# A change to a kernel

A Trainium2 kernel in raw Bass. Each change is traced through the code before it is run; then its result is given, and at the end why.

## The inputs

The reference program's inputs, by name, type and shape:

~~~text
x: float32 [3125, 256]
src: int32 [53125]
dst: int32 [53125]
edge_weight: float32 [53125]
L0_gnn_weight_l: float32 [256, 256]
L0_gnn_bias_l: float32 [256]
L0_gnn_weight_r: float32 [256, 256]
L0_gnn_bias_r: float32 [256]
L0_ffn_gate_w: float32 [256, 8]
L0_ffn_gate_b: float32 [8]
L0_ffn_w1: float32 [8, 256, 1024]
L0_ffn_b1: float32 [8, 1024]
L0_ffn_w2: float32 [8, 1024, 256]
L0_ffn_b2: float32 [8, 256]
~~~

## The kernel

This version passes the check below. Parts that the changes do not touch are left out, as marked.

~~~python
import concourse.bass as bass
from concourse import mybir
from contextlib import ExitStack
P = 128
N_NODES, D, F_HID, N_EXP = 3125, 256, 1024, 8
N_EDGES = 53125
KD = D // P
KF = F_HID // P
NB = -(-N_NODES // P)
LAST = N_NODES - (NB - 1) * P
EP = 125
EC = N_EDGES // EP
SC = 5
CC = EC // SC
UN = 5
NG = NB // UN
PIECE = CC // NG
HALVES = ((0, (PIECE + 1) // 2), ((PIECE + 1) // 2, PIECE))
CAP = 512
NJ = CAP // P
REC = 6
ROUNDS = -(-EP * CC // CAP)
LW = NB * REC
SLOTS = 489
ROWS_E = 512
NT = ROWS_E // P
ROW = 2 * D + 2
EPS = 1e-5
FLT_MAX = 3.4028234663852886e38
FAR = 65536.0
assert EP * EC == N_EDGES and SC * CC == EC and NG * PIECE == CC and NG * UN == NB
def graph_moe(nc, x, src, dst, edge_weight, weight_l, bias_l, weight_r, bias_r,
# ... lines 33 to 35 left out
    ALU = mybir.AluOpType
    ACT = mybir.ActivationFunctionType
    AX = mybir.AxisListType
    ctx = ExitStack()
    def sb(name, shape, dt):
        return ctx.enter_context(nc.sbuf_tensor(name, shape, dt))
    def pb(name, shape, dt=f32):
        return ctx.enter_context(nc.psum_tensor(name, shape, dt))
    def sem(name):
        return ctx.enter_context(nc.semaphore(name))
    with ctx:
        ident = sb("ident", [P, P], f32)
        before = sb("before", [EP, EP], bf16)
# ... lines 49 to 53 left out
        iota_node = sb("iota_node", [P, P], f32)
# ... lines 55 to 75 left out
        acc = sb("acc", [P, NB, D], f32)
        early = sb("early", [P, 2 * NB * D], f32)
        parts = {}
        def place(name, at, words, rows=P):
            parts[name] = (at, at + words)
            assert at + words <= 2 * NB * D
            return early[0:rows, at:at + words]
        xT = place("xT", 0, NB * D).rearrange("p (n d) -> p n d", d=D)
        h_sb = place("h", NB * D, NB * D).rearrange("p (n d) -> p n d", d=D)
        hot = place("hot", NB * D, UN * NJ * P).rearrange("p (n m) -> p n m", m=P)
# ... lines 86 to 91 left out
        moments = sb("moments", [P, NB, 2], f32)
        rstd = sb("rstd", [P, NB, 1], f32)
        moments2 = sb("moments2", [P, UN, 2], f32)
        rstd2 = sb("rstd2", [P, UN, 1], f32)
        xn = sb("xn", [P, UN, D], f32)
        xt = sb("xt", [P, UN, D], f32)
# ... lines 98 to 103 left out
        e_bits = landed[0:EP, 0:4 * EC].bitcast(i32).rearrange("p (i c) -> p i c", i=4)
        w_rest = landed[0:EP, 4 * EC:5 * EC]
        rank_top = sb("rank_top", [EP, 1], f32)
        rank_max = sb("rank_max", [1, 1], i32)
        blk = sb("blk", [EP, EC], f32)
        rec = sb("rec", [EP, EC, REC], bf16)
        in_blk = sb("in_blk", [EP, NB * CC], bf16)
        count = sb("count", [EP, NB * CC], f32)
        total = sb("total", [EP, NB], bf16)
        rank = sb("rank", [EP, EC], f32)
        t_dst = sb("t_dst", [P, (SC + 1) * NB * NJ], u32)
        tmp_dst = sb("tmp_dst", [P, NJ, NB], f32)
        t_src = sb("t_src", [P, (SC + 1) * NB * NJ], f32)
        t_w = sb("t_w", [P, (SC + 1) * NB * NJ], f32)
# ... lines 118 to 128 left out
        ps_sort = pb("ps_sort", [P, 4, 512])
        def b(i):
            return ps_sort[:, i, :] if i < 4 else bank[i - 4][:, :]
        TP, HL = (0, 1, 0, 1, 0), (4, 5, 6, 4, 5)
        AG = (4, 5, 6, 4, 5)
        UP, DOWN = (2, 3, 4, 2, 3, 4, 2, 3), (5, 6, 7, 5)
        LG = b(2)[:, 0:UN * N_EXP].rearrange("p (u e) -> p u e", e=N_EXP)
        POS = b(3)[:, 0:UN * N_EXP].rearrange("p (u e) -> p u e", e=N_EXP)
        def used(banks, u):
            n = len(banks)
            return next(v for v in range(n + u - 1, -1, -1) if banks[v % n] == banks[u]) + 1
        names = ("const passed consts2 edges_in w_in x_in x_ready bits_ready parts_ready wparts_ready total_ready base_ready "
                 "var_ready std_ready xn_ready tp_ready xt_ready hp_ready h_evac h_stored mom_ready norm_ready block_ready row_ready xr_ready tail_ready "
                 "blk_ready rank_ready sort_used sort_done table_ready idx_ready hot_ready agg_done "
                 "acc_added zeroed x2_ready x1_copied tp2_ready xt2_ready lg_ready lmax_ready exp_ready "
                 "hote_ready pos_ready slot_ready drow_free dispatched x1_out "
                 "xs_free tpe_ready xte_ready hl_ready relu_done y_ready y_read z_ready z_free b1_in b1_t b1_ready "
                 "top_ready top_t max_ready").split()
        S = {n: sem(n) for n in names}
        S["fetch"] = [sem(f"fetch{u}") for u in range(UN)]
        R = {n: sem("more_" + n) for n in ("rank_ready row_ready sort_used sort_done table_ready idx_ready hot_ready "
# ... lines 150 to 155 left out
        s_out = [sem(f"out_tile{t}") for t in range(NT)]
        def after(eng, semaphore, value):
            eng.wait_ge(semaphore, value)
            eng.sem_inc(S["passed"], 1)
        def record_rows(eng, s, g, c0, c1):
            return eng.tensor_tensor(
                at_blk[:, c0:c1, :].rearrange("p c (b i) -> p c b i", i=REC),
                in_blk[:, :].rearrange("p (b c) -> p c b", c=CC)[:, bass.ds(g * PIECE + c0, c1 - c0), :, None]
                .broadcast_to([EP, c1 - c0, NB, REC]),
                rec[:, bass.ds(s * CC + g * PIECE + c0, c1 - c0), None, :].broadcast_to([EP, c1 - c0, NB, REC]),
                ALU.mult)
        def more_rounds(eng, free, body):
            eng.wait_ge(S["max_ready"], 1)
            largest = eng.value_load(rank_max[0:1, 0:1], min_val=0, max_val=EP * CC)
            with eng.If(largest > CAP):
                for name, n in free:
                    eng.sem_inc(R[name], n)
                with eng.Fori(1, ROUNDS) as r:
                    with eng.If(largest > r * CAP):
                        with eng.Fori(0, SC) as s:
                            k = (r - 1) * SC + s
                            body(s, k)
                            eng.wait_ge(R["swept"], k + 1)
                            eng.sem_inc(S["passed"], 1)
        block = ctx.enter_context(nc.Block())
        @block.sync
        def _(sp):
            e_view = "(p c) -> p c"
            sp.dma_start(e_src[:, :], src.rearrange(e_view, c=EC)).then_inc(S["edges_in"], 16)
            sp.dma_start(e_dst[:, :], dst.rearrange(e_view, c=EC)).then_inc(S["edges_in"], 16)
            sp.dma_start(e_w[:, :], edge_weight.rearrange(e_view, c=EC)).then_inc(S["edges_in"], 16)
            sp.wait_ge(S["consts2"], 1)
            for g in range(NG):
                n = UN if g < NG - 1 else UN - 1
                sp.dma_start(acc[:, g * UN:g * UN + n, :], x[g * UN * P:(g * UN + n) * P, :].rearrange(
                    "(n p) d -> p n d", p=P)).then_inc(s_x[g], 16)
            sp.dma_start(acc[0:LAST, NB - 1, :], x[(NB - 1) * P:N_NODES, :]).then_inc(s_x[NG - 1], 16)
            for g in range(NG):
                sp.wait_ge(s_x[g], 16 if g < NG - 1 else 32)
                sp.sem_inc(S["x_ready"], 1)
            with sp.Fori(0, NG) as g:
                sp.wait_ge(S["h_evac"], g * UN + 2 * UN)
                sp.dma_start(h_rows[bass.ds(g * (UN * P), UN * P), :].rearrange("(n p) d -> p n d", p=P),
                             h_sb[:, bass.ds(g * UN, UN), :]).then_inc(S["h_stored"], 16)
            sp.wait_ge(S["zeroed"], 1)
            sp.dma_start(dispatch.rearrange("(n p) w -> p n w", p=P),
                         zero_row[:, None, :].broadcast_to([P, N_EXP * NT, ROW])).then_inc(S["dispatched"], 16)
            sp.wait_ge(S["table_ready"], SC)
            sp.wait_ge(S["max_ready"], 1)
            sp.wait_ge(S["tail_ready"], 1)
            for e in range(2):
                sp.dma_start(w1_sb[:, e, :, :], w1[e].rearrange("(k p) f -> p k f", p=P)).then_inc(s_w[e], 16)
                sp.dma_start(w2_sb[:, e, :, :], w2[e].rearrange("(f p) d -> p f d", p=P)).then_inc(s_w[e], 16)
            sp.wait_ge(S["acc_added"], SC * NB + UN)
            sp.dma_start(out[0:(NB - 1) * P, :].rearrange("(n p) d -> p n d", p=P), acc[:, 0:NB - 1, :]
                         ).then_inc(S["x1_out"], 16)
            sp.dma_start(out[(NB - 1) * P:N_NODES, :], acc[0:LAST, NB - 1, :]).then_inc(S["x1_out"], 16)
            def load_rows(e, s):
                sp.wait_ge(S["xs_free"], e + 1)
                sp.dma_start(xs[:, s, :, :], dispatch[bass.ds(e * ROWS_E, ROWS_E), :].rearrange(
                    "(t p) w -> p t w", p=P)).then_inc(s_xs[s], 16)
            sp.wait_ge(S["drow_free"], NG + 1)
            load_rows(0, 0)
            with sp.Fori(0, (N_EXP - 2) // 2) as q:
# ... lines 220 to 229 left out
        def _(pool):
# ... lines 231 to 268 left out
            pool.drain()
            pool.tensor_tensor(rec[:, :, 5], w_rest, rec[:, :, 4], ALU.subtract
                               ).then_inc(S["wparts_ready"], 1)
            def normalize(g):
                pool.wait_ge(S["norm_ready"], g + 1)
                for u in range(UN):
                    t = g * UN + u
                    pool.wait_ge(S["tp_ready"], t + 1)
                    pool.tensor_scalar(xn[:, u, :], acc[:, t, :], moments[:, t, 0:1], rstd[:, t, :],
                                       ALU.subtract, ALU.mult).then_inc(S["xn_ready"], 1)
            def rows(g):
                for c0, c1 in HALVES:
                    after(pool, S["sort_used"], 2 * g + (1 if c0 == 0 else 2))
                    record_rows(pool, 0, g, c0, c1).then_inc(S["row_ready"], 1)
            for g in range(NG):
                normalize(g)
            pool.wait_ge(S["block_ready"], 1)
            pool.wait_ge(S["parts_ready"], 1)
            with pool.Fori(0, NG) as g:
                rows(g)
            def gathers(Q, n):
                for u in range(UN):
                    after(pool, Q["idx_ready"], n * UN + (u + 1))
                    for j in range(NJ):
                        pool.indirect_dma_start(
                            fetched[:, u * NJ + j, :], None, h_rows,
                            bass.IndirectOffsetOnAxis(ap=idx[:, u, j:j + 1], axis=0)).then_inc(Q["fetch"][u], 16)
            def scatters(g):
                for u in range(UN):
                    after(pool, S["slot_ready"], g + 1)
                    pool.indirect_dma_start(
                        dispatch, bass.IndirectOffsetOnAxis(ap=slot[:, u:u + 1], axis=0), drow[:, u, :], None,
                        bounds_check=N_EXP * ROWS_E - 1, oob_is_err=False).then_inc(s_disp[u], 16)
                for u in range(UN):
                    after(pool, s_disp[u], (g + 1) * 16)
                pool.sem_inc(S["drow_free"], 1)
# ... lines 305 to 307 left out
            def more(s, k):
                with pool.Fori(0, NG) as g:
                    gathers(R, k * NG + g)
# ... lines 311 to 331 left out
        def _(act):
# ... lines 333 to 343 left out
            act.sem_inc(S["xt_ready"], UN)
            act.sem_inc(S["h_evac"], UN)
# ... lines 346 to 351 left out
            act.wait_ge(S["b1_t"], 1)
            act.activation(b1_cols[:, :], b(7)[:, 0:N_EXP * KF], ACT.Copy).then_inc(S["b1_ready"], 1)
            def root(i, dev):
                act.wait_ge(S["var_ready"], i + 1)
                act.activation(dev, dev, ACT.Sqrt).then_inc(S["std_ready"], 1)
            def turned_out(g):
                for u in range(UN):
                    act.wait_ge(S["tp_ready"], g * UN + (UN + u + 1))
                    act.wait_ge(S["hp_ready"], g * UN + (u + 1))
                    act.activation(xt[:, u, :], b(TP[u])[:, 0:D], ACT.Copy).then_inc(S["xt_ready"], 1)
            def h_out(g):
                for u in range(UN):
                    act.wait_ge(S["hp_ready"], g * UN + (UN + u + 1))
                    act.activation(h_sb[:, g * UN + u, :], b(HL[u])[:, 0:D], ACT.Copy
                                   ).then_inc(S["h_evac"], 1)
            def keep(g):
                act.activation(xT[:, bass.ds(g * UN, UN), :], xt[:, :, :], ACT.Copy)
                act.drain()
            root(0, rstd[:, 0:UN, :])
            with act.Fori(0, NG - 1) as g:
                turned_out(g)
                root(g + 1, rstd[:, bass.ds(g * UN + UN, UN), :])
                h_out(g)
                keep(g)
            turned_out(NG - 1)
            h_out(NG - 1)
            keep(NG - 1)
            def copy_idx(Q, at, n, u):
                act.wait_ge(Q["agg_done"], n * UN + (u + 1))
                act.activation(idx[:, u, :], t_dst[:, bass.ds(at * (UN * NJ) + u * NJ, NJ)], ACT.Copy
                               ).then_inc(Q["idx_ready"], 1)
            with act.Fori(0, SC - 1) as s:
                act.wait_ge(S["table_ready"], s + 1)
                with act.Fori(0, NG) as g:
                    for u in range(UN):
                        copy_idx(S, s * NG + g, s * NG + g, u)
            def route(g):
                act.wait_ge(S["drow_free"], g + 1)
                for u in range(UN):
                    act.wait_ge(S["acc_added"], g * UN + ((SC - 1) * NB + UN + u + 1))
                    act.activation(drow[:, u, 0:D], acc[:, g * UN + u, :], ACT.Copy).then_inc(S["x1_copied"], 1)
                root(g + NG, rstd2[:, :, :])
                for u in range(UN):
                    act.wait_ge(S["tp2_ready"], g * UN + (u + 1))
                    act.wait_ge(S["lg_ready"], g + 1)
                    act.activation(xt[:, u, :], b(TP[u])[:, 0:D], ACT.Copy).then_inc(S["xt2_ready"], 1)
                act.wait_ge(S["lmax_ready"], g + 1)
                act.activation(sm[:, 1, :, :], sm[:, 0, :, :], ACT.Exp).then_inc(S["exp_ready"], 1)
            def more(s, k):
                act.wait_ge(R["table_ready"], k + 1)
                with act.Fori(0, NG) as g:
                    for u in range(UN):
                        copy_idx(R, g + SC * NG, k * NG + g, u)
            def own_rows(g):
                for u in range(UN):
                    act.wait_ge(S["lg_ready"], g + 1)
                    act.activation(xr[:, u, :], xT[:, g * UN + u, :], ACT.Copy).then_inc(S["xr_ready"], 1)
            more_rounds(act, (), more)
            own_rows(0)
            for u in range(UN):
                copy_idx(S, (SC - 1) * NG, (SC - 1) * NG, u)
            with act.Fori(0, NG - 1) as g:
                for u in range(UN):
# ... lines 415 to 419 left out
            with act.Fori(0, N_EXP // 2) as q:
                for s in range(2):
                    for k in range(KD):
                        act.wait_ge(S["tpe_ready"], 4 * q + (2 * s + k + 1))
                        act.activation(xnT[:, s, k, :], b(k), ACT.Copy).then_inc(S["xte_ready"], 1)
                    for f in range(KF):
                        act.wait_ge(S["hl_ready"], 16 * q + (8 * s + f + 1))
# ... lines 427 to 430 left out
        def _(pe):
            pe.sem_inc(S["agg_done"], UN)
            pe.sem_inc(S["tp_ready"], UN)
            pe.sem_inc(S["hp_ready"], UN)
            pe.sem_inc(S["sort_used"], 2)
# ... lines 436 to 439 left out
                         ).then_inc(S["b1_t"], 1)
            pe.wait_ge(S["w_in"], 96)
            pe.wait_ge(S["b1_ready"], 1)
            with pe.Fori(0, NG) as g:
                for u in range(UN):
                    pe.wait_ge(S["xn_ready"], g * UN + (u + 1))
                    pe.wait_ge(S["xt_ready"], g * UN + used(TP, u))
                    for k in range(KD):
                        last = pe.transpose(b(TP[u])[:, k * P:(k + 1) * P], xn[:, u, k * P:(k + 1) * P], ident[:, :])
                    last.then_inc(S["tp_ready"], 1)
                for u in range(UN):
                    pe.wait_ge(S["xt_ready"], g * UN + (UN + u + 1))
                    pe.wait_ge(S["h_evac"], g * UN + used(HL, u))
                    for k in range(KD):
                        last = pe.matmul(b(HL[u])[:, 0:D], lhsT=xt[:, u, k * P:(k + 1) * P],
                                         rhs=wlr[:, k, 0:D], start=(k == 0), stop=(k == KD - 1))
                    last.then_inc(S["hp_ready"], 1)
            def base(s):
                pe.wait_ge(S["total_ready"], s + 1)
                pe.matmul(b(7)[0:EP, 0:NB], lhsT=before[:, :], rhs=total[:, :], start=True, stop=True
                          ).then_inc(S["base_ready"], 1)
            def open_sort():
                for j in range(NJ):
                    pe.matmul(ps_sort[:, j, 0:LW], lhsT=zero_bf[0:EP, 0:P], rhs=zero_bf[0:EP, 0:LW],
                              start=True, stop=False)
            def close_sort(Q):
                for j in range(NJ):
                    last = pe.matmul(ps_sort[:, j, 0:LW], lhsT=zero_bf[0:EP, 0:P], rhs=zero_bf[0:EP, 0:LW],
                                     start=False, stop=True)
                last.then_inc(Q["sort_done"], 1)
            def sort_piece(Q, m):
                for i, (c0, c1) in enumerate(HALVES):
                    pe.wait_ge(Q["row_ready"], 2 * m + (i + 1))
                    for c in range(c0, c1):
                        pe.wait_ge(Q["rank_ready"], m * PIECE + (c + 1))
                        for j in range(NJ):
                            last = pe.matmul(ps_sort[:, j, 0:LW], lhsT=at_rank[:, c, j * P:(j + 1) * P],
                                             rhs=at_blk[:, c, :], start=False, stop=False)
                    last.then_inc(Q["sort_used"], 1)
            def aggregate(Q, n, us=range(UN), own=False):
                for u in us:
                    pe.wait_ge(Q["acc_added"], n * UN + used(AG, u))
                    if own:
                        pe.wait_ge(S["xr_ready"], (n - (SC - 1) * NG) * UN + (u + 1))
                        for k in range(KD):
                            pe.matmul(b(AG[u])[:, 0:D], lhsT=xr[:, u, k * P:(k + 1) * P],
                                      rhs=wlr[:, k, D:2 * D], start=(k == 0), stop=False)
                        for i in range(2):
                            pe.matmul(b(AG[u])[:, 0:D], lhsT=ones_row[:, :], rhs=bias[:, i, :],
                                      start=False, stop=False)
                    pe.wait_ge(Q["fetch"][u], n * (16 * NJ) + 16 * NJ)
                    pe.wait_ge(Q["hot_ready"], n * (UN * NJ) + (u + 1) * NJ)
                    for j in range(NJ):
                        last = pe.matmul(b(AG[u])[:, 0:D], lhsT=hot[:, u * NJ + j, :],
                                         rhs=fetched[:, u * NJ + j, :],
                                         start=(j == 0 and not own), stop=(j == NJ - 1))
                    last.then_inc(Q["agg_done"], 1)
            base(0)
            open_sort()
            with pe.Fori(0, NG) as g:
                sort_piece(S, g)
            close_sort(S)
            with pe.Fori(0, SC - 1) as s:
                aggregate(S, s * NG, range(0, 2))
                base(s + 1)
                aggregate(S, s * NG, range(2, UN))
                pe.wait_ge(S["table_ready"], s + 1)
                open_sort()
                sort_piece(S, (s + 1) * NG)
                with pe.Fori(1, NG - 1) as g:
                    sort_piece(S, (s + 1) * NG + g)
                    aggregate(S, s * NG + g)
                sort_piece(S, (s + 1) * NG + (NG - 1))
                close_sort(S)
                aggregate(S, s * NG + (NG - 1))
            pe.wait_ge(S["top_ready"], 1)
            pe.transpose(b(7)[0:1, 0:EP], rank_top[:, :], ident[0:EP, 0:EP]).then_inc(S["top_t"], 1)
            def more(s, k):
                open_sort()
                with pe.Fori(0, NG) as g:
                    sort_piece(R, k * NG + g)
                close_sort(R)
                with pe.Fori(0, NG) as g:
                    aggregate(R, k * NG + g)
            more_rounds(pe, (("agg_done", UN), ("sort_used", 2)), more)
            def route(g):
                for u in range(UN):
                    pe.wait_ge(S["x2_ready"], g * UN + (u + 1))
                    pe.wait_ge(S["xt2_ready"], g * UN + used(TP, u))
                    for k in range(KD):
                        last = pe.transpose(b(TP[u])[:, k * P:(k + 1) * P],
                                            drow[:, u, D + k * P:D + (k + 1) * P], ident[:, :])
                    last.then_inc(S["tp2_ready"], 1)
                for u in range(UN):
                    pe.wait_ge(S["xt2_ready"], g * UN + (UN + u + 1))
                    for k in range(KD):
                        pe.matmul(LG[:, u, :], lhsT=xt[:, u, k * P:(k + 1) * P], rhs=gw[:, k, :],
                                  start=(k == 0), stop=False)
                    last = pe.matmul(LG[:, u, :], lhsT=ones_row[:, :], rhs=gb[:, :], start=False, stop=True)
                last.then_inc(S["lg_ready"], 1)
                pe.wait_ge(S["hote_ready"], g + 1)
                for u in range(UN):
                    pe.matmul(POS[:, u, :], lhsT=ones[:, :], rhs=hot_sum[:, :], start=True, stop=False)
                    for v in range(u):
                        pe.matmul(POS[:, u, :], lhsT=ones[:, :], rhs=hot_e[:, v, :], start=False, stop=False)
                    last = pe.matmul(POS[:, u, :], lhsT=upto[:, :], rhs=hot_e[:, u, :], start=False, stop=True)
                last.then_inc(S["pos_ready"], 1)
            pe.wait_ge(S["top_ready"], 1)
            pe.transpose(b(7)[0:1, 0:EP], rank_top[:, :], ident[0:EP, 0:EP]).then_inc(S["top_t"], 1)
            def more(s, k):
                open_sort()
                with pe.Fori(0, NG) as g:
                    sort_piece(R, k * NG + g)
                close_sort(R)
                with pe.Fori(0, NG) as g:
                    aggregate(R, k * NG + g)
            more_rounds(pe, (("agg_done", UN), ("sort_used", 1)), more)
            with pe.Fori(0, NG) as g:
                aggregate(S, g + (SC - 1) * NG, own=True)
                route(g)
            def turn_rows(e, s):
                pe.wait_ge(s_xs[s], 8 * (e - s) + 16)
                pe.wait_ge(S["xte_ready"], 2 * e + 2)
                for k in range(KD):
                    for t in range(NT):
                        last = pe.transpose(b(k)[:, t * P:(t + 1) * P], xs[:, s, t, D + k * P:D + (k + 1) * P],
                                            ident[:, :])
                    last.then_inc(S["tpe_ready"], 1)
            def up(e, s):
                pe.wait_ge(s_w[s], 16 * (e - s) + 32)
                pe.wait_ge(S["xte_ready"], 2 * e + 4)
                for f in range(KF):
                    pe.wait_ge(S["relu_done"], 8 * e + used(UP, f))
                    for k in range(KD):
                        last = pe.matmul(b(UP[f])[:, 0:SLOTS], lhsT=w1_sb[:, s, k, f * P:(f + 1) * P],
                                         rhs=xnT[:, s, k, 0:SLOTS], start=(k == 0), stop=(k == KD - 1))
                    last.then_inc(S["hl_ready"], 1)
            def down(e, s):
                pe.wait_ge(S["relu_done"], 8 * e + 2 * KF)
                for t in range(NT):
                    rows = P if t < NT - 1 else SLOTS - (NT - 1) * P
                    pe.wait_ge(S["y_read"], 4 * e + used(DOWN, t))
                    for f in range(KF):
                        last = pe.matmul(b(DOWN[t])[0:rows, 0:D], lhsT=hid[:, s, f, t * P:t * P + rows],
                                         rhs=w2_sb[:, s, f, :], start=(f == 0), stop=(f == KF - 1))
                    last.then_inc(S["y_ready"], 1)
# ... lines 586 to 599 left out
        def _(dve):
            dve.sem_inc(S["acc_added"], UN)
            dve.sem_inc(S["xt2_ready"], UN)
# ... lines 603 to 606 left out
            dve.sem_inc(S["z_free"], 1)
            dve.sem_inc(S["drow_free"], 1)
            dve.memset(zero_bf[:, :], 0.0)
            dve.wait_ge(S["edges_in"], 48)
            for i, (data, op, by) in enumerate(((e_src, ALU.logical_shift_right, 7), (e_src, ALU.bitwise_and, 127),
                                                (e_dst, ALU.logical_shift_right, 4), (e_dst, ALU.bitwise_and, 15))):
                last = dve.tensor_scalar(e_bits[:, i, :], data[:, :], by, None, op)
            last.then_inc(S["bits_ready"], 1)
            dve.wait_ge(S["const"], 1)
            dve.tensor_copy(iota_rank[:, :], iota_i[:, :])
            dve.tensor_scalar(valid[:, :], token1[:, :], float(N_NODES), None, ALU.is_le)
            blkT = in_blk[:, :].rearrange("p (b c) -> p b c", c=CC)
            countT = count[:, :].rearrange("p (b c) -> p b c", c=CC)
            def block_hot(s):
                dve.tensor_tensor(blkT, blk[:, None, bass.ds(s * CC, CC)].broadcast_to([EP, NB, CC]),
                                  iota_block[0:EP, :, None].broadcast_to([EP, NB, CC]), ALU.is_equal)
                dve.drain()
            def running_count(s):
                dve.tensor_tensor_scan(count[:, :], run[:, :], in_blk[:, :], 0.0, ALU.mult, ALU.add)
                dve.drain()
                dve.tensor_copy(total[:, :], countT[:, :, CC - 1]).then_inc(S["total_ready"], 1)
            def place_count(s):
                dve.wait_ge(S["base_ready"], s + 1)
                dve.tensor_tensor(countT, countT, b(7)[0:EP, 0:NB, None].broadcast_to([EP, NB, CC]), ALU.add)
                dve.drain()
                dve.tensor_tensor(count[:, :], count[:, :], in_blk[:, :], ALU.mult)
                dve.drain()
                dve.tensor_reduce(rank[:, bass.ds(s * CC, CC)], count[:, :].rearrange("p (b c) -> p c b", c=CC),
                                  AX.X, ALU.add)
                dve.drain()
            def ranks(s):
                block_hot(s)
                dve.sem_inc(S["block_ready"], 1)
                running_count(s)
                place_count(s)
            def build_piece(Q, s, g, m, rows=True):
                for c0, c1 in HALVES:
                    dve.wait_ge(Q["sort_used"], 2 * m + (1 if c0 == 0 else 2))
                    if rows:
                        record_rows(dve, s, g, c0, c1).then_inc(Q["row_ready"], 1)
                    for c in range(c0, c1):
                        dve.tensor_scalar(at_rank[:, c, :], iota_rank[0:EP, :],
                                          rank[:, bass.ds(s * CC + g * PIECE + c, 1)], None,
                                          ALU.is_equal).then_inc(Q["rank_ready"], 1)
            def take_table(Q, at, k):
                dve.wait_ge(Q["sort_done"], k + 1)
                def part(i):
                    return ps_sort[:, 0:NJ, 0:LW].rearrange("p j (b i) -> p j b i", i=REC)[:, :, :, i]
                def table(t):
                    return t[:, bass.ds(at * (NB * NJ), NB * NJ)].rearrange("p (b j) -> p j b", j=NJ)
                dve.tensor_copy(table(t_src), part(0))
                dve.tensor_copy(table(t_w), part(3))
                dve.tensor_scalar(tmp_dst[:, :, :], part(1), 16.0, None, ALU.mult)
                dve.drain()
                dve.tensor_tensor(table(t_w), table(t_w), part(4), ALU.add)
                dve.tensor_tensor(table(t_dst), tmp_dst[:, :, :], part(2), ALU.add)
                dve.drain()
                dve.tensor_tensor(table(t_w), table(t_w), part(5), ALU.add)
                dve.drain()
                dve.sem_inc(Q["table_ready"], 1)
            def weighted_hot(Q, at_n, n):
                for u in range(UN):
                    dve.wait_ge(Q["agg_done"], n * UN + (u + 1))
                    for j in range(NJ):
                        at = at_n * (UN * NJ) + (u * NJ + j)
                        dve.tensor_scalar(hot[:, u * NJ + j, :], iota_node[:, :], t_src[:, bass.ds(at, 1)],
                                          t_w[:, bass.ds(at, 1)], ALU.is_equal, ALU.mult
                                          ).then_inc(Q["hot_ready"], 1)
            def add_blocks(Q, n, g, us=range(UN)):
                for u in us:
                    dve.wait_ge(Q["agg_done"], n * UN + (UN + u + 1))
                    dve.tensor_tensor(acc[:, g * UN + u, :], acc[:, g * UN + u, :], b(AG[u])[:, 0:D], ALU.add
                                      ).then_inc(Q["acc_added"], 1)
            def spread(i, g, mom, dev):
                for u in range(UN):
                    dve.bn_stats(stats[:, u, :], acc[:, g * UN + u, :])
                dve.drain()
                for u in range(UN):
                    dve.bn_aggr(mom[:, u, :], stats[:, u, :])
                dve.drain()
                dve.tensor_scalar(dev, mom[:, :, 1:2], EPS, None, ALU.add).then_inc(S["var_ready"], 1)
                dve.wait_ge(S["std_ready"], i + 1)
                dve.reciprocal(dev, dev)
                dve.drain()
            for g in range(NG):
                dve.wait_ge(S["x_ready"], g + 1)
                own = slice(g * UN, g * UN + UN)
                spread(g, g, moments[:, own, :], rstd[:, own, :])
                dve.sem_inc(S["norm_ready"], 1)
            dve.wait_ge(S["parts_ready"], 1)
            ranks(0)
            with dve.Fori(0, NG) as g:
                build_piece(S, 0, g, g, rows=False)
            take_table(S, 0, 0)
            dve.wait_ge(S["h_stored"], NG * 16)
            with dve.Fori(0, SC - 1) as s:
                n0 = s * NG
                weighted_hot(S, n0, n0)
                block_hot(s + 1)
                running_count(s + 1)
                add_blocks(S, n0, 0, range(0, 2))
                place_count(s + 1)
                add_blocks(S, n0, 0, range(2, UN))
                build_piece(S, s + 1, 0, n0 + NG)
                with dve.Fori(1, NG - 1) as g:
                    weighted_hot(S, n0 + g, n0 + g)
                    build_piece(S, s + 1, g, n0 + NG + g)
                    add_blocks(S, n0 + g, g)
                weighted_hot(S, n0 + (NG - 1), n0 + (NG - 1))
                build_piece(S, s + 1, NG - 1, n0 + (2 * NG - 1))
                take_table(S, s + 1, s + 1)
                add_blocks(S, n0 + (NG - 1), NG - 1)
            dve.tensor_reduce(rank_top[:, :], rank[:, :], AX.X, ALU.max).then_inc(S["top_ready"], 1)
            dve.wait_ge(S["top_t"], 1)
            dve.tensor_reduce(rank_max[:, :], b(7)[0:1, 0:EP], AX.X, ALU.max).then_inc(S["max_ready"], 1)
            def more(s, k):
                with dve.If(s == 0):
                    dve.tensor_scalar(rank[:, :], rank[:, :], float(-CAP), None, ALU.add)
                    dve.drain()
                block_hot(s)
                with dve.Fori(0, NG) as g:
                    build_piece(R, s, g, k * NG + g)
                take_table(R, SC, k)
                with dve.Fori(0, NG) as g:
                    weighted_hot(R, g + SC * NG, k * NG + g)
                    add_blocks(R, k * NG + g, g)
                dve.drain()
                dve.sem_inc(R["swept"], 1)
            more_rounds(dve, (("acc_added", UN),), more)
            dve.sem_inc(S["tail_ready"], 1)
            def smv(i):
                return sm[:, i, :, :]
            def wide(ap):
                return ap[:, :, None].broadcast_to([P, UN, N_EXP])
            rev5 = rev[:, None, :].broadcast_to([P, UN, N_EXP])
            MAXL, SUM, RCP, PRB, TOP, PLACE, OVER, AT = (sc1[:, i, :] for i in range(8))
            with dve.Fori(0, NG) as g:
                n = g + (SC - 1) * NG
                weighted_hot(S, n, n)
                add_blocks(S, n, g)
                dve.drain()
                after(dve, S["drow_free"], g + 1)
                spread(g + NG, g, moments2[:, :, :], rstd2[:, :, :])
                for u in range(UN):
                    dve.tensor_scalar(drow[:, u, D:2 * D], acc[:, g * UN + u, :], moments2[:, u, 0:1],
                                      rstd2[:, u, :], ALU.subtract, ALU.mult).then_inc(S["x2_ready"], 1)
                dve.wait_ge(S["lg_ready"], g + 2)
                dve.tensor_reduce(MAXL, LG, AX.X, ALU.max)
                dve.drain()
                dve.tensor_tensor(smv(0), LG, wide(MAXL), ALU.subtract).then_inc(S["lmax_ready"], 1)
                dve.wait_ge(S["exp_ready"], g + 1)
                dve.tensor_reduce(SUM, smv(1), AX.X, ALU.add)
# ... lines 759 to 793 left out
                dve.drain()
                dve.wait_ge(S["x1_copied"], g * UN + UN)
                dve.sem_inc(S["slot_ready"], 1)
            with dve.Fori(0, N_EXP // 2) as q:
                for s in range(2):
                    dve.wait_ge(s_xs[s], 16 * q + 16)
                    dve.wait_ge(S["z_free"], 2 * q + (s + 1))
# ... lines 801 to 827 left out
_INS = ['x', 'src', 'dst', 'edge_weight', 'L0_gnn_weight_l', 'L0_gnn_bias_l', 'L0_gnn_weight_r', 'L0_gnn_bias_r',
        'L0_ffn_gate_w', 'L0_ffn_gate_b', 'L0_ffn_w1', 'L0_ffn_b1', 'L0_ffn_w2', 'L0_ffn_b2']
def kernel(**inputs):
# ... lines 831 to 836 left out
    for name in _INS:
        a = _np.ascontiguousarray(inputs[name])
        arrays[f"in_{name}_dram"] = a
        args.append(nc.dram_tensor(f"in_{name}_dram", a.shape, _mybir.dt.from_np(a.dtype), kind="ExternalInput").ap())
    h_rows = nc.dram_tensor("h_rows", (NB * P, D), _mybir.dt.float32, kind="Internal").ap()
    dispatch = nc.dram_tensor("dispatch", (N_EXP * ROWS_E, ROW), _mybir.dt.float32, kind="Internal").ap()
    out = nc.dram_tensor("out_0_dram", (N_NODES, D), _mybir.dt.float32, kind="ExternalOutput").ap()
# ... lines 844 to 847 left out
~~~

## The check

Each version is built for the chip and then run in the instruction-level simulator with its race detector on. The run must end, and the outputs must be finite and agree with the reference within bounds. A version can fail by a data race, a semaphore race, a deadlock, NaN or inf, wrong values, a read of memory that it has not written, or a refusal by the build. The simulator fills memory that was never written with NaN and refuses most reads of bytes that still belong to an earlier tile.

## Change 1, to the kernel above

~~~diff
--- before.py
+++ after.py
@@ -104,6 +104,8 @@
         e_bits = landed[0:EP, 0:4 * EC].bitcast(i32).rearrange("p (i c) -> p i c", i=4)
         w_rest = landed[0:EP, 4 * EC:5 * EC]
         rank_top = sb("rank_top", [EP, 1], f32)
+        rank_new = sb("rank_new", [1, 1], f32)
+        rank_run = sb("rank_run", [1, 1], f32)
         rank_max = sb("rank_max", [1, 1], i32)
         blk = sb("blk", [EP, EC], f32)
         rec = sb("rec", [EP, EC, REC], bf16)
@@ -129,8 +131,10 @@
         ps_sort = pb("ps_sort", [P, 4, 512])
         def b(i):
             return ps_sort[:, i, :] if i < 4 else bank[i - 4][:, :]
-        TP, HL = (0, 1, 0, 1, 0), (4, 5, 6, 4, 5)
+        HL = (4, 5, 6, 4, 5)
         AG = (4, 5, 6, 4, 5)
+        TP = (7, 7, 7, 7, 7)
+        TP2 = (0, 1, 0, 1, 0)
         UP, DOWN = (2, 3, 4, 2, 3, 4, 2, 3), (5, 6, 7, 5)
         LG = b(2)[:, 0:UN * N_EXP].rearrange("p (u e) -> p u e", e=N_EXP)
         POS = b(3)[:, 0:UN * N_EXP].rearrange("p (u e) -> p u e", e=N_EXP)
@@ -138,7 +142,7 @@
             n = len(banks)
             return next(v for v in range(n + u - 1, -1, -1) if banks[v % n] == banks[u]) + 1
         names = ("const passed consts2 edges_in w_in x_in x_ready bits_ready parts_ready wparts_ready total_ready base_ready "
-                 "var_ready std_ready xn_ready tp_ready xt_ready hp_ready h_evac h_stored mom_ready norm_ready block_ready row_ready xr_ready tail_ready "
+                 "var_ready std_ready xn_ready tp_ready xt_ready hp_ready h_evac h_stored mom_ready calm block_ready row_ready xr_ready tail_ready "
                  "blk_ready rank_ready sort_used sort_done table_ready idx_ready hot_ready agg_done "
                  "acc_added zeroed x2_ready x1_copied tp2_ready xt2_ready lg_ready lmax_ready exp_ready "
                  "hote_ready pos_ready slot_ready drow_free dispatched x1_out "
@@ -165,9 +169,10 @@
                 rec[:, bass.ds(s * CC + g * PIECE + c0, c1 - c0), None, :].broadcast_to([EP, c1 - c0, NB, REC]),
                 ALU.mult)
         def more_rounds(eng, free, body):
-            eng.wait_ge(S["max_ready"], 1)
+            eng.wait_ge(S["max_ready"], SC)
             largest = eng.value_load(rank_max[0:1, 0:1], min_val=0, max_val=EP * CC)
             with eng.If(largest > CAP):
+                eng.wait_ge(S["calm"], 1)
                 for name, n in free:
                     eng.sem_inc(R[name], n)
                 with eng.Fori(1, ROUNDS) as r:
@@ -201,7 +206,7 @@
             sp.dma_start(dispatch.rearrange("(n p) w -> p n w", p=P),
                          zero_row[:, None, :].broadcast_to([P, N_EXP * NT, ROW])).then_inc(S["dispatched"], 16)
             sp.wait_ge(S["table_ready"], SC)
-            sp.wait_ge(S["max_ready"], 1)
+            sp.wait_ge(S["max_ready"], SC)
             sp.wait_ge(S["tail_ready"], 1)
             for e in range(2):
                 sp.dma_start(w1_sb[:, e, :, :], w1[e].rearrange("(k p) f -> p k f", p=P)).then_inc(s_w[e], 16)
@@ -269,19 +274,11 @@
             pool.drain()
             pool.tensor_tensor(rec[:, :, 5], w_rest, rec[:, :, 4], ALU.subtract
                                ).then_inc(S["wparts_ready"], 1)
-            def normalize(g):
-                pool.wait_ge(S["norm_ready"], g + 1)
-                for u in range(UN):
-                    t = g * UN + u
-                    pool.wait_ge(S["tp_ready"], t + 1)
-                    pool.tensor_scalar(xn[:, u, :], acc[:, t, :], moments[:, t, 0:1], rstd[:, t, :],
-                                       ALU.subtract, ALU.mult).then_inc(S["xn_ready"], 1)
             def rows(g):
                 for c0, c1 in HALVES:
                     after(pool, S["sort_used"], 2 * g + (1 if c0 == 0 else 2))
                     record_rows(pool, 0, g, c0, c1).then_inc(S["row_ready"], 1)
-            for g in range(NG):
-                normalize(g)
+            pool.drain()
             pool.wait_ge(S["block_ready"], 1)
             pool.wait_ge(S["parts_ready"], 1)
             with pool.Fori(0, NG) as g:
@@ -354,28 +351,16 @@
             def root(i, dev):
                 act.wait_ge(S["var_ready"], i + 1)
                 act.activation(dev, dev, ACT.Sqrt).then_inc(S["std_ready"], 1)
-            def turned_out(g):
-                for u in range(UN):
-                    act.wait_ge(S["tp_ready"], g * UN + (UN + u + 1))
-                    act.wait_ge(S["hp_ready"], g * UN + (u + 1))
-                    act.activation(xt[:, u, :], b(TP[u])[:, 0:D], ACT.Copy).then_inc(S["xt_ready"], 1)
-            def h_out(g):
-                for u in range(UN):
-                    act.wait_ge(S["hp_ready"], g * UN + (UN + u + 1))
-                    act.activation(h_sb[:, g * UN + u, :], b(HL[u])[:, 0:D], ACT.Copy
-                                   ).then_inc(S["h_evac"], 1)
-            def keep(g):
-                act.activation(xT[:, bass.ds(g * UN, UN), :], xt[:, :, :], ACT.Copy)
-                act.drain()
-            root(0, rstd[:, 0:UN, :])
-            with act.Fori(0, NG - 1) as g:
-                turned_out(g)
-                root(g + 1, rstd[:, bass.ds(g * UN + UN, UN), :])
-                h_out(g)
-                keep(g)
-            turned_out(NG - 1)
-            h_out(NG - 1)
-            keep(NG - 1)
+            for g in range(NG):
+                for v in ((0, 1) if g == 0 else (g + 1,)):
+                    if v < NG:
+                        root(v, rstd[:, v * UN:(v + 1) * UN, :])
+                for t in range(g * UN, (g + 1) * UN):
+                    act.wait_ge(S["tp_ready"], UN + t + 1)
+                    act.activation(xT[:, t, :], b(TP[t % UN])[:, 0:D], ACT.Copy).then_inc(S["xt_ready"], 1)
+                for t in range(g * UN, (g + 1) * UN):
+                    act.wait_ge(S["hp_ready"], UN + t + 1)
+                    act.activation(h_sb[:, t, :], b(HL[t % UN])[:, 0:D], ACT.Copy).then_inc(S["h_evac"], 1)
             def copy_idx(Q, at, n, u):
                 act.wait_ge(Q["agg_done"], n * UN + (u + 1))
                 act.activation(idx[:, u, :], t_dst[:, bass.ds(at * (UN * NJ) + u * NJ, NJ)], ACT.Copy
@@ -394,7 +379,7 @@
                 for u in range(UN):
                     act.wait_ge(S["tp2_ready"], g * UN + (u + 1))
                     act.wait_ge(S["lg_ready"], g + 1)
-                    act.activation(xt[:, u, :], b(TP[u])[:, 0:D], ACT.Copy).then_inc(S["xt2_ready"], 1)
+                    act.activation(xt[:, u, :], b(TP2[u])[:, 0:D], ACT.Copy).then_inc(S["xt2_ready"], 1)
                 act.wait_ge(S["lmax_ready"], g + 1)
                 act.activation(sm[:, 1, :, :], sm[:, 0, :, :], ACT.Exp).then_inc(S["exp_ready"], 1)
             def more(s, k):
@@ -440,18 +425,20 @@
                          ).then_inc(S["b1_t"], 1)
             pe.wait_ge(S["w_in"], 96)
             pe.wait_ge(S["b1_ready"], 1)
-            with pe.Fori(0, NG) as g:
-                for u in range(UN):
-                    pe.wait_ge(S["xn_ready"], g * UN + (u + 1))
+            def project(g):
+                for u in range(UN):
+                    t = g * UN + u
+                    pe.wait_ge(S["xn_ready"], t + 1)
                     pe.wait_ge(S["xt_ready"], g * UN + used(TP, u))
                     for k in range(KD):
                         last = pe.transpose(b(TP[u])[:, k * P:(k + 1) * P], xn[:, u, k * P:(k + 1) * P], ident[:, :])
                     last.then_inc(S["tp_ready"], 1)
                 for u in range(UN):
-                    pe.wait_ge(S["xt_ready"], g * UN + (UN + u + 1))
+                    t = g * UN + u
+                    pe.wait_ge(S["xt_ready"], UN + t + 1)
                     pe.wait_ge(S["h_evac"], g * UN + used(HL, u))
                     for k in range(KD):
-                        last = pe.matmul(b(HL[u])[:, 0:D], lhsT=xt[:, u, k * P:(k + 1) * P],
+                        last = pe.matmul(b(HL[u])[:, 0:D], lhsT=xT[:, t, k * P:(k + 1) * P],
                                          rhs=wlr[:, k, 0:D], start=(k == 0), stop=(k == KD - 1))
                     last.then_inc(S["hp_ready"], 1)
             def base(s):
@@ -494,26 +481,35 @@
                                          rhs=fetched[:, u * NJ + j, :],
                                          start=(j == 0 and not own), stop=(j == NJ - 1))
                     last.then_inc(Q["agg_done"], 1)
+            project(0)
+            project(1)
             base(0)
+            pe.wait_ge(S["top_ready"], 1)
+            project(2)
             open_sort()
-            with pe.Fori(0, NG) as g:
+            for g in range(NG):
+                if g + 3 < NG:
+                    project(g + 3)
                 sort_piece(S, g)
             close_sort(S)
+            def top(s):
+                pe.wait_ge(S["top_ready"], s + 1)
+                pe.transpose(b(7)[0:1, 0:EP], rank_top[:, :], ident[0:EP, 0:EP]).then_inc(S["top_t"], 1)
+            top(0)
             with pe.Fori(0, SC - 1) as s:
                 aggregate(S, s * NG, range(0, 2))
                 base(s + 1)
                 aggregate(S, s * NG, range(2, UN))
+                top(s + 1)
                 pe.wait_ge(S["table_ready"], s + 1)
                 open_sort()
                 sort_piece(S, (s + 1) * NG)
                 with pe.Fori(1, NG - 1) as g:
+                    aggregate(S, s * NG + g)
                     sort_piece(S, (s + 1) * NG + g)
-                    aggregate(S, s * NG + g)
                 sort_piece(S, (s + 1) * NG + (NG - 1))
                 close_sort(S)
                 aggregate(S, s * NG + (NG - 1))
-            pe.wait_ge(S["top_ready"], 1)
-            pe.transpose(b(7)[0:1, 0:EP], rank_top[:, :], ident[0:EP, 0:EP]).then_inc(S["top_t"], 1)
             def more(s, k):
                 open_sort()
                 with pe.Fori(0, NG) as g:
@@ -525,9 +521,9 @@
             def route(g):
                 for u in range(UN):
                     pe.wait_ge(S["x2_ready"], g * UN + (u + 1))
-                    pe.wait_ge(S["xt2_ready"], g * UN + used(TP, u))
+                    pe.wait_ge(S["xt2_ready"], g * UN + used(TP2, u))
                     for k in range(KD):
-                        last = pe.transpose(b(TP[u])[:, k * P:(k + 1) * P],
+                        last = pe.transpose(b(TP2[u])[:, k * P:(k + 1) * P],
                                             drow[:, u, D + k * P:D + (k + 1) * P], ident[:, :])
                     last.then_inc(S["tp2_ready"], 1)
                 for u in range(UN):
@@ -544,16 +540,6 @@
                         pe.matmul(POS[:, u, :], lhsT=ones[:, :], rhs=hot_e[:, v, :], start=False, stop=False)
                     last = pe.matmul(POS[:, u, :], lhsT=upto[:, :], rhs=hot_e[:, u, :], start=False, stop=True)
                 last.then_inc(S["pos_ready"], 1)
-            pe.wait_ge(S["top_ready"], 1)
-            pe.transpose(b(7)[0:1, 0:EP], rank_top[:, :], ident[0:EP, 0:EP]).then_inc(S["top_t"], 1)
-            def more(s, k):
-                open_sort()
-                with pe.Fori(0, NG) as g:
-                    sort_piece(R, k * NG + g)
-                close_sort(R)
-                with pe.Fori(0, NG) as g:
-                    aggregate(R, k * NG + g)
-            more_rounds(pe, (("agg_done", UN), ("sort_used", 1)), more)
             with pe.Fori(0, NG) as g:
                 aggregate(S, g + (SC - 1) * NG, own=True)
                 route(g)
@@ -607,6 +593,7 @@
             dve.sem_inc(S["z_free"], 1)
             dve.sem_inc(S["drow_free"], 1)
             dve.memset(zero_bf[:, :], 0.0)
+            dve.memset(rank_run[:, :], 0.0)
             dve.wait_ge(S["edges_in"], 48)
             for i, (data, op, by) in enumerate(((e_src, ALU.logical_shift_right, 7), (e_src, ALU.bitwise_and, 127),
                                                 (e_dst, ALU.logical_shift_right, 4), (e_dst, ALU.bitwise_and, 15))):
@@ -664,14 +651,19 @@
                 dve.tensor_tensor(table(t_w), table(t_w), part(5), ALU.add)
                 dve.drain()
                 dve.sem_inc(Q["table_ready"], 1)
-            def weighted_hot(Q, at_n, n):
-                for u in range(UN):
+            def weighted_hot(Q, at_n, n, us=range(UN)):
+                for u in us:
                     dve.wait_ge(Q["agg_done"], n * UN + (u + 1))
                     for j in range(NJ):
                         at = at_n * (UN * NJ) + (u * NJ + j)
                         dve.tensor_scalar(hot[:, u * NJ + j, :], iota_node[:, :], t_src[:, bass.ds(at, 1)],
                                           t_w[:, bass.ds(at, 1)], ALU.is_equal, ALU.mult
                                           ).then_inc(Q["hot_ready"], 1)
+            def add_and_next(n, g, us=range(UN), later=True):
+                for u in us:
+                    add_blocks(S, n, g, (u,))
+                    if later:
+                        weighted_hot(S, n + 1, n + 1, (u,))
             def add_blocks(Q, n, g, us=range(UN)):
                 for u in us:
                     dve.wait_ge(Q["agg_done"], n * UN + (UN + u + 1))
@@ -688,37 +680,61 @@
                 dve.wait_ge(S["std_ready"], i + 1)
                 dve.reciprocal(dev, dev)
                 dve.drain()
-            for g in range(NG):
+            def normalize(g):
                 dve.wait_ge(S["x_ready"], g + 1)
                 own = slice(g * UN, g * UN + UN)
                 spread(g, g, moments[:, own, :], rstd[:, own, :])
-                dve.sem_inc(S["norm_ready"], 1)
+                for u in range(UN):
+                    t = g * UN + u
+                    dve.wait_ge(S["tp_ready"], t + 1)
+                    dve.tensor_scalar(xn[:, u, :], acc[:, t, :], moments[:, t, 0:1], rstd[:, t, :],
+                                      ALU.subtract, ALU.mult).then_inc(S["xn_ready"], 1)
+            def top(s):
+                dve.tensor_reduce(rank_top[:, :], rank[:, bass.ds(s * CC, CC)], AX.X, ALU.max
+                                  ).then_inc(S["top_ready"], 1)
+            def keep_top(s):
+                dve.wait_ge(S["top_t"], s + 1)
+                dve.tensor_reduce(rank_new[:, :], b(7)[0:1, 0:EP], AX.X, ALU.max)
+                dve.drain()
+                dve.tensor_tensor(rank_run[:, :], rank_run[:, :], rank_new[:, :], ALU.max)
+                dve.drain()
+                dve.tensor_copy(rank_max[:, :], rank_run[:, :]).then_inc(S["max_ready"], 1)
+            normalize(0)
+            normalize(1)
             dve.wait_ge(S["parts_ready"], 1)
-            ranks(0)
-            with dve.Fori(0, NG) as g:
+            block_hot(0)
+            dve.sem_inc(S["block_ready"], 1)
+            running_count(0)
+            normalize(2)
+            place_count(0)
+            top(0)
+            for g in range(NG):
+                if g + 3 < NG:
+                    normalize(g + 3)
                 build_piece(S, 0, g, g, rows=False)
             take_table(S, 0, 0)
+            keep_top(0)
             dve.wait_ge(S["h_stored"], NG * 16)
+            weighted_hot(S, 0, 0)
+            dve.wait_ge(S["wparts_ready"], 1)
             with dve.Fori(0, SC - 1) as s:
                 n0 = s * NG
-                weighted_hot(S, n0, n0)
                 block_hot(s + 1)
                 running_count(s + 1)
-                add_blocks(S, n0, 0, range(0, 2))
+                add_and_next(n0, 0, range(0, 2))
                 place_count(s + 1)
-                add_blocks(S, n0, 0, range(2, UN))
+                top(s + 1)
+                add_and_next(n0, 0, range(2, UN))
                 build_piece(S, s + 1, 0, n0 + NG)
+                keep_top(s + 1)
                 with dve.Fori(1, NG - 1) as g:
-                    weighted_hot(S, n0 + g, n0 + g)
                     build_piece(S, s + 1, g, n0 + NG + g)
-                    add_blocks(S, n0 + g, g)
-                weighted_hot(S, n0 + (NG - 1), n0 + (NG - 1))
+                    add_and_next(n0 + g, g)
                 build_piece(S, s + 1, NG - 1, n0 + (2 * NG - 1))
                 take_table(S, s + 1, s + 1)
-                add_blocks(S, n0 + (NG - 1), NG - 1)
-            dve.tensor_reduce(rank_top[:, :], rank[:, :], AX.X, ALU.max).then_inc(S["top_ready"], 1)
-            dve.wait_ge(S["top_t"], 1)
-            dve.tensor_reduce(rank_max[:, :], b(7)[0:1, 0:EP], AX.X, ALU.max).then_inc(S["max_ready"], 1)
+                add_and_next(n0 + (NG - 1), NG - 1)
+            dve.drain()
+            dve.sem_inc(S["calm"], 1)
             def more(s, k):
                 with dve.If(s == 0):
                     dve.tensor_scalar(rank[:, :], rank[:, :], float(-CAP), None, ALU.add)
@@ -730,6 +746,11 @@
                 with dve.Fori(0, NG) as g:
                     weighted_hot(R, g + SC * NG, k * NG + g)
                     add_blocks(R, k * NG + g, g)
+                for u in range(UN):
+                    for j in range(NJ):
+                        at = (SC - 1) * NG * UN * NJ + u * NJ + j
+                        dve.tensor_scalar(hot[:, u * NJ + j, :], iota_node[:, :], t_src[:, at:at + 1],
+                                          t_w[:, at:at + 1], ALU.is_equal, ALU.mult)
                 dve.drain()
                 dve.sem_inc(R["swept"], 1)
             more_rounds(dve, (("acc_added", UN),), more)
@@ -740,10 +761,9 @@
                 return ap[:, :, None].broadcast_to([P, UN, N_EXP])
             rev5 = rev[:, None, :].broadcast_to([P, UN, N_EXP])
             MAXL, SUM, RCP, PRB, TOP, PLACE, OVER, AT = (sc1[:, i, :] for i in range(8))
-            with dve.Fori(0, NG) as g:
+            def route(g, later):
                 n = g + (SC - 1) * NG
-                weighted_hot(S, n, n)
-                add_blocks(S, n, g)
+                add_and_next(n, g, later=later)
                 dve.drain()
                 after(dve, S["drow_free"], g + 1)
                 spread(g + NG, g, moments2[:, :, :], rstd2[:, :, :])
@@ -794,6 +814,9 @@
                 dve.drain()
                 dve.wait_ge(S["x1_copied"], g * UN + UN)
                 dve.sem_inc(S["slot_ready"], 1)
+            with dve.Fori(0, NG - 1) as g:
+                route(g, True)
+            route(NG - 1, False)
             with dve.Fori(0, N_EXP // 2) as q:
                 for s in range(2):
                     dve.wait_ge(s_xs[s], 16 * q + 16)
~~~

### Trace

1. Hunks in order.
 - New SBUF `rank_new` and `rank_run` ([1,1] f32).
 - `TP` becomes bank 7 for all u; `TP2` (banks 0, 1) serves the router.
 - Semaphore `norm_ready` goes, `calm` comes.
 - `more_rounds` and sync wait `max_ready` SC=5; the taken branch waits `calm`.
 - Pool loses `normalize` and gains a drain.
 - ACT evacuates bank 7 into `xT[:, t, :]`, the banks of `HL` into `h_sb`, in unrolled loops with a new order of `root`.
 - PE gets `project(g)` reading `xT`, interleaved with `base(0)` and the slice 0 sort; `top(s)` per slice; aggregate before sort in the inner loop; the second copy of the top/more block goes.
 - DVE normalizes, keeps a running max, builds `hot` one block ahead through `add_and_next`, waits `wparts_ready`; `more` rebuilds `hot`; the tail loop becomes `route(g, later)`.

2. Constants: NB=25, NG=5, UN=5, NJ=4, CC=85, PIECE=17, halves (0,9),(9,17). For equal banks `used(TP,u)` scans from v=4+u and hits at once, giving 5+u.

3. Bank 7 under `project`. The transpose of tile t waits `xt_ready` >= 5g+5+u = 5+t. ACT starts the count at 5 and adds one per tile, so tiles 0..t-1 are evacuated. Tile 0 waits 5; tile 12 waits 17; tile 24 waits 29. The bias transpose also uses `b(7)`; PE waits `b1_ready`, set by ACT's read. The matmul for t waits `xt_ready` >= 6+t, so `xT[:, t, :]` is complete, and the projection never rewrites it.

4. `xn` reuse: DVE waits `tp_ready` >= t+1 with initial 5, so tile t-5 is transposed. `moments` and `rstd` come from the same engine; `dve.drain()` follows both `bn_aggr` and `reciprocal`, so the scalars are not stale, a hazard the Trainium skill's VectorE page warns of.

5. Can the one-ahead roots deadlock? ACT at g=0 does root 0 and 1. Root 1 needs `var_ready` 2, from `normalize(1)`, which DVE reaches after the xn writes of group 0 (waits 1..5, already met). The writes of `normalize(1)` wait 6..10, met by `project(0)`. ACT at g=1 blocks in root(2) before evacuating tile 5, so `project(1)` stops before tile 6 (`xt_ready` 11). DVE needs nothing of `project(1)` before the spread in `normalize(2)`: `parts_ready`, `block_hot(0)` and `running_count(0)` come first. Root 2 fires, tile 5 is evacuated, `tp_ready` climbs to 15, and DVE's waits 11..15 pass.

6. Next, `place_count(0)` waits `base_ready` 1. PE issues `base(0)` after `project(1)` with `total_ready` already 1. PE then waits `top_ready` 1, DVE's next increment. `project(2)` stops at tile 11 until root(3), from `normalize(3)` in build trip 0; DVE gets there, since `top(0)` waits on nothing. Trip 0's build waits `sort_used` 1 and 2, initially 2. Then `normalize(4)` feeds root(4), freeing `project(3)`; build 1 waits 3 and 4, supplied by `sort_piece(S, 0)` right after it. Root(5) is skipped by `v < NG`. `project(4)` waits `xn_ready` 21..25, whose DVE writes need `tp_ready` 21..25 from `project(3)`. The chain ends.

7. Other tenants of bank 7. `base(0)` follows `project(1)`, whose last matmul waited `xt_ready` 15: ACT's reads are done. `project(2)` follows `top_ready` 1, set after the drained read in `place_count`. `top(0)` follows `project(4)`, fully evacuated. Could `base(s+1)` overwrite what `keep_top(s)` reads? It waits `total_ready` s+2, raised after `keep_top(s)` read and drained. `top(s+1)` waits DVE's `top_ready`, after the drained place read. Closed by `pe.wait_ge(S["top_ready"], s + 1)`.

8. `rank_top`: DVE rewrites it in `top(s+1)` only after `keep_top(s)` waited `top_t` s+1, so PE has read it. `rank_run` is memset to 0 long before and drained; max, drain, then `tensor_copy` to i32. `max_ready` reaches 1+4=5, matching every wait; `rank_max` is not written afterwards. The maximum over slices equals the old one over all of `rank`. Ranks are non-negative, so seed 0 is harmless.

9. Loop s=0, block 0. PE: aggregate u 0..1, base, aggregate u 2..4, top. u=3 waits `acc_added` 6 and u=4 waits 7; DVE's first `add_and_next` gives 6 and 7 before `place_count(1)`. That place read waits base, which PE issues before u 2..4. `keep_top(1)` waits `top_t` 2, which PE reaches without needing it; build 0 of slice 1 waits `sort_used` 11/12 = 2+10, met.
 Middle trip g=2: PE aggregates n=2, then sorts. DVE builds piece 7 (`sort_used` 15/16: piece 6, sorted in the trip before), then adds. PE's u=3 waits for the add of u=0, which DVE issues once the build is finished. The PE sort needs only the finished build. No cycle.
 Last: PE sorts piece 4 after aggregate 3; `take_table` waits `sort_done`, which precedes aggregate 4.

10. `hot` one ahead: `add_blocks` waits `agg_done` n*5+5+u+1; `weighted_hot` for n+1 waits the same number, so PE has finished reading that u of n. For n=4 the next entry is 5, table 1, just taken and drained. After s=3 it writes n=20. `route(0)` does not rebuild it; `more`, if taken, clobbers `hot` and restores it from column 400 = 20*20. `route(4, False)` stops at n=24, last column 499 of 600. `Fori(0, 4)` plus one call covers g 0..4.

11. Did the pool carry an order now lost? DVE's `record_rows` reads `rec`; the new `wparts_ready` wait covers it. Pool's reads of `in_blk` precede `row_ready`, the PE sort and `sort_done`, hence the next `block_hot`. PE's `before`, the unseen placement of `landed` beside `early`, and pool's wait before gathers are left out; what prints shows no conflict. `zero_bf` comes from DVE, ordered through `xn_ready`.

12. ACT's `own_rows` reads `xT` without the removed drain. `act.wait_ge(S["max_ready"], SC)` follows a chain through `xt_ready`, PE matmuls, the sort and DVE, so those writes are complete. `h_sb` tiles: `h_evac` starts at 5, sync waits 10..30, and DVE waits all 80 of `h_stored` before touching `hot`.

13. `HL` banks: u=3 waits `h_evac` 5g+6, the evacuation of u=0. The router's `TP2` keeps the old banks and `used(TP2,u)`; sorting has ended by then. `root(g + NG)` expects `var_ready` from 6, after five normalizes. `calm` is raised once; waits on it sit only in the taken branch, keeping credits and `more` behind slice work.

14. New operands: DVE `tensor_scalar` with two f32 pointers from SBUF, ACT Copy from PSUM, and PE reading SBUF `xT` are all legal. Space grows by two one-word tiles.

15. Weighing: no fault survives in the printed lines. The riskiest new access is bank 7 shared by projection, base and top, closed by the `xt_ready` waits together with the `top_ready` and `total_ready` waits. Remaining doubt is in hidden aliases that the pool's old place in the chain might have protected. The forecast is a pass.

Verdict before the run: it passes the check (chance of passing: 80 in 100).

### Result

The version failed with a data race.

~~~text
RaceCondition: Single-core race (core 0)
READ(t_dst) without proper synchronization with prior op WRITE(t_dst) which is DVE instruction #1132, but this READ is only synchronized with DVE instructions through #1127.
Prior Instruction I-4952 : DVE TensorTensor out=[dt.uint32@t_dst_set:R[DVE_tmp_4953][[600, 128], [1, 4], [4, 25]]] in=[dt.float32@tmp_dst_set:[[100, 128], [1, 100]], dt.float32@ps_sort_set+2:[[2048, 128], [512, 4], [6, 25]]] op=AluOpType.add 
Current Instruction I-1140 : ACT Activation wait:S[agg_done]>=101 out=[dt.uint32@idx_set:[[20, 128], [1, 4]]] in=[dt.uint32@t_dst_set+400:[[600, 128], [1, 4]], 0, 1, 0] func=ActivationFunctionType.Copy  update:S[idx_ready]++1
~~~

## Trying a fix

The race is between ACT's `copy_idx(S, (SC - 1) * NG, (SC - 1) * NG, u)`, which reads `t_dst` from column 400, and the DVE add in `take_table(S, s + 1, s + 1)` that writes the last table. Its wait, `agg_done` >= 20*5+1 = 101, counts PE's initial 5 and 96 aggregates, so it ends with block 19, u=0. That aggregate needs only the closed sort, not DVE's table. Before, `max_ready` came once, after every slice, and ordered the copy. The change raises it in `keep_top(s + 1)`, so its fifth increment precedes the last `take_table`. Earlier slices wait `table_ready` s+1; the last has no such wait. The repair must wait for count SC, raised after the drained writes. Waiting there, not on `calm`, keeps the early maximum and leaves the adds out of the wait. Sync already waits for it, and `more` waits `R["table_ready"]`.

~~~diff
--- before.py
+++ after.py
@@ -393,4 +393,5 @@
                     act.activation(xr[:, u, :], xT[:, g * UN + u, :], ACT.Copy).then_inc(S["xr_ready"], 1)
             more_rounds(act, (), more)
+            act.wait_ge(S["table_ready"], SC)
             own_rows(0)
             for u in range(UN):
~~~

The count reaches 5 only after the drain behind the last table's writes, so every later `copy_idx` of the tail sees them. No cycle arises: the last sort needs aggregates through block 18, whose indices ACT copied earlier, and nothing in `take_table` needs `own_rows(0)`. No space or count changes. The remaining risk is another order that the late `max_ready` once gave, through aliases in left-out lines; the printed consumers look covered. Chance of passing: 82 in 100.

The patched version passed the check.

The run confirms that the race is gone and that no second fault shows in the check; the patched version was not run on a chip. The patch cures the fault. Standing before `own_rows(0)`, the wait also holds back the `xr` copies, which need no table, so that overlap is given up. The first try's "needs only the closed sort" is false: `aggregate` also waits for `acc_added` (99), `fetch` and `hot_ready`.

## Why change 1 failed

A wait orders a read only behind what the counted increments follow. `agg_done` at 101 says that `hot` and `fetched` were consumed, and nothing of the table for the next slice. That table was protected before the change because `more_rounds` waited for a `max_ready` that DVE raised after the last `take_table` and its drains.

A chip would be exposed too: the Trainium skill's architecture page says engines run in parallel and are ordered only by semaphores. The table's columns have no earlier writer in the printed code, so, unless a left-out line fills them, a losing read would give meaningless gather indices. No run shows whether a chip's timing would lose the race.

The trace in hindsight. Step 8 went wrong by omission: "`max_ready` reaches 1+4=5, matching every wait". It checked the count and `rank_max`, but did not ask what else the old wait had ordered. Sync had its own `sp.wait_ge(S["table_ready"], SC)`; ACT had none for the last table, while its loop over the first four slices had `act.wait_ge(S["table_ready"], s + 1)`. That contrast shows the gap before any run, and the patched version fills it.

Step 10 followed the last table only on DVE, and no step visited ACT's `copy_idx` at n=20. Step 15's statement that no fault survives in the printed lines is therefore false. Step 12 used the same ACT wait correctly for `xT`, whose writes do come before `keep_top(4)`; the bank and count arithmetic of steps 3 and 9 holds.

To carry over. When a semaphore's increment moves earlier in its engine's program, list every access behind each of its waits and check that the accesses it used to cover, here the writes of the last `take_table`, are still ordered, by that wait or by another.
